# A change to a kernel

A Trainium2 kernel in Tile for eight cores. Each change is traced through the code before it is run; then its result is given, and at the end why.

## The inputs

From the reference program:

~~~python
kernel_name = 'mk_vit_tower_cls_d1_tok_img512_r4_650008'
~~~

The reference program's inputs, by name, type and shape, before any split over the cores:

~~~text
x: bfloat16 [64, 3, 224, 224]
cls_tok: bfloat16 [1, 1, 128]
L0_tok_W_main: bfloat16 [64, 768]
L0_tok_b_main: bfloat16 [64]
L0_tok_W_sx: bfloat16 [16, 768]
L0_tok_b_sx: bfloat16 [16]
L0_tok_W_sy: bfloat16 [16, 768]
L0_tok_b_sy: bfloat16 [16]
L0_tok_ln_g: bfloat16 [128]
L0_tok_ln_b: bfloat16 [128]
L0_attn_w_qkv: bfloat16 [384, 128]
L0_attn_w_proj: bfloat16 [128, 128]
L0_attn_b_proj: bfloat16 [128]
L0_ffn_router_w: bfloat16 [64, 128]
L0_ffn_bias: bfloat16 [64]
L0_ffn_shared_w_gate: bfloat16 [2, 64, 128]
L0_ffn_shared_w_up: bfloat16 [2, 64, 128]
L0_ffn_shared_w_down: bfloat16 [2, 128, 64]
L0_ffn_w_gate: bfloat16 [64, 64, 128]
L0_ffn_w_up: bfloat16 [64, 64, 128]
L0_ffn_w_down: bfloat16 [64, 128, 64]
~~~

## The kernel

This version passes the check below.

~~~python
import numpy as np
import ml_dtypes
import concourse.bass as bass
from concourse import mybir
BF = mybir.dt.bfloat16
F16 = mybir.dt.float16
F32 = mybir.dt.float32
AF = mybir.ActivationFunctionType
ALU = mybir.AluOpType
AX = mybir.AxisListType
PSUM = bass.MemoryType.PSUM
T = 394
S = 197
CAP = 2364.0
DELTA = 4.0
GROUP = [list(range(8))]
TS = (0, 98, 197, 295)
RS = (0, 98, 197, 295)
def input_shard_spec():
    return {}
def _consts():
    I = np.eye(128, dtype=np.float32)
    C = I - 1.0 / 128
    M = [C.copy()] + [np.zeros((128, 128), np.float32) for _ in range(4)]
    for o in range(16):
        M[1][80 + o] = C[64 + o]
        M[2][64 + o] = C[80 + o]
        M[3][112 + o] = C[96 + o]
        M[4][96 + o] = C[112 + o]
    sel = np.zeros((128, 128), np.float32)
    for r in range(128):
        sel[r // 2, r] = 1.0
    cn = np.zeros((128, 2), np.float32)
    cn[0:98, 0] = 1.0
    cn[0:99, 1] = 1.0
    R = np.zeros((128, 128), np.float32)
    R[:80, :80] = I[:80, :80]
    R[64:80, 80:96] = np.eye(16)
    R[96:112, 96:112] = np.eye(16)
    R[96:112, 112:128] = np.eye(16)
    M.append(R @ C)
    h = np.concatenate(M + [I, sel, cn], 1).astype(np.float16)
    ones = np.full((128, 128), 1.0 / 128, np.float32)
    b = np.concatenate([I, ones, np.ones((128, 32), np.float32)], 1).astype(ml_dtypes.bfloat16)
    f = np.zeros((128, 4), np.float32)
    f[:, 0] = 1e-5
    f[16::32, 1] = 1.0
    w = np.zeros((8, 8), np.float16)
    for p in range(8):
        w[p, :p] = 1.0
    return h, b, f, w
def kernel(tc, ins, outs):
    nc = tc.nc
    out = outs[0]
    with (
        tc.tile_pool(name="cst", bufs=1) as cst,
        tc.tile_pool(name="img", bufs=2) as img,
        tc.tile_pool(name="wk", bufs=4) as wk,
        tc.tile_pool(name="st", bufs=4) as st,
        tc.tile_pool(name="moe", bufs=3) as mo,
        tc.tile_pool(name="a2p", bufs=8) as a2p,
        tc.tile_pool(name="xp", bufs=3) as xp,
        tc.tile_pool(name="pep", bufs=3) as pep,
        tc.tile_pool(name="pgu", bufs=2, space=PSUM) as pgu,
        tc.tile_pool(name="pfr", bufs=4, space=PSUM) as pfr,
    ):
        _body(tc, nc, ins, out, cst, img, wk, st, mo, a2p, xp, pep, pgu, pfr)
def _body(tc, nc, ins, out, cst, img, wk, st, mo, a2p, xp, pep, pgu, pfr):
    V, A, P, G = nc.vector, nc.scalar, nc.tensor, nc.gpsimd
    pid = nc.sync.partition_id()
    def D(name):
        return ins[name][:]
    ch, cb, cf, cw = _consts()
    h_sb = cst.tile([128, 1026], F16, name="h_sb")
    b_sb = cst.tile([128, 288], BF, name="b_sb")
    f_sb = cst.tile([128, 4], F32, name="f_sb")
    wp_sb = cst.tile([8, 2], F16, name="wp_sb")
    wn = cst.tile([128, 2048], BF, name="wn")
    V.memset(wn[64:128, 0:768], 0.0)
    V.memset(wn[:, 768:1024], 0.0)
    V.memset(wn[:, 1792:2048], 0.0)
    xt = {}
    def load_x(q):
        t = xp.tile([128, 14, 224], BF, name=f"xt{q}", tag="xt")
        for i in range(2):
            for c in range(3):
                src = ins["x"][bass.ds(pid * 2 + (16 * q + i), 1), c, :, :]
                nc.sync.dma_start(
                    out=t[64 * i + 16 * c : 64 * i + 16 * c + 16],
                    in_=src.rearrange("o (ph py) x -> py (o ph) x", py=16),
                )
        xt[q] = t
    load_x(0)
    f2 = "o c y x -> o (c y x)"
    A.dma_start(out=b_sb[:], in_=nc.inline_tensor(cb, name="cb")[:])
    A.dma_start(out=wn[0:64, 0:768], in_=D("L0_tok_W_main").rearrange(f2) if len(ins["L0_tok_W_main"].shape) == 4 else D("L0_tok_W_main"))
    A.dma_start(out=wn[64:80, 0:768], in_=D("L0_tok_W_sx"))
    sy = D("L0_tok_W_sy").rearrange("o (c y) -> o c y", c=3)
    wn3 = wn[:, 0:768].rearrange("o (c y) -> o c y", c=3)
    A.dma_start(out=wn3[96:112, :, 128:256], in_=sy[:, :, 0:128])
    A.dma_start(out=wn3[112:128, :, 0:128], in_=sy[:, :, 128:256])
    G.dma_start(out=h_sb[:], in_=nc.inline_tensor(ch, name="ch")[:])
    G.dma_start(out=f_sb[:], in_=nc.inline_tensor(cf, name="cf")[:])
    A.preload_act_table_set("natural_log_exp_and_others")
    cwd = nc.inline_tensor(cw, name="cw")
    V.memset(wp_sb[:, 1:2], 1.0)
    M = [h_sb[:, 128 * k : 128 * k + 128] for k in range(6)]
    id16, sel = h_sb[:, 768:896], h_sb[0:64, 896:1024]
    idb, onesD, ones32 = b_sb[:, 0:128], b_sb[:, 128:256], b_sb[:, 256:288]
    epsc, onec = f_sb[:, 0:1], f_sb[:, 1:2]
    vec = cst.tile([128, 8], BF, name="vec")
    vecf = cst.tile([128, 8], F32, name="vecf")
    def col(ap):
        return ap.unsqueeze(1)
    V.memset(vec[:], 0.0)
    G.dma_start(out=vec[0:64, 0:1], in_=col(D("L0_tok_b_main")))
    G.dma_start(out=vec[64:80, 0:1], in_=col(D("L0_tok_b_sx")))
    G.dma_start(out=vec[96:112, 0:1], in_=col(D("L0_tok_b_sy")))
    G.dma_start(out=vec[:, 1:2], in_=col(D("L0_tok_ln_g")))
    G.dma_start(out=vec[:, 2:3], in_=col(D("L0_tok_ln_b")))
    G.dma_start(out=vec[:, 3:4], in_=col(D("L0_attn_b_proj")))
    G.dma_start(out=vec[:, 4:5], in_=D("cls_tok").rearrange("a b d -> d (a b)"))
    V.tensor_copy(out=vecf[:], in_=vec[:])
    qkv_n = cst.tile([128, 3, 128], BF, name="qkv_n")
    G.dma_start(out=qkv_n[:], in_=D("L0_attn_w_qkv").rearrange("(t o) d -> o t d", t=3))
    pr_n = cst.tile([128, 128], BF, name="pr_n")
    G.dma_start(out=pr_n[:], in_=D("L0_attn_w_proj"))
    rw_n = cst.tile([64, 128], BF, name="rw_n")
    G.dma_start(out=rw_n[:], in_=D("L0_ffn_router_w"))
    rb = cst.tile([100, 64], BF, name="rb")
    G.dma_start(out=rb[:], in_=D("L0_ffn_bias").partition_broadcast(100))
    load_x(1)
    load_x(2)
    wn3g = cst.tile([128, 2, 4, 128], BF, name="wn3g")
    wn3d = cst.tile([128, 64, 8], BF, name="wn3d")
    for t, n in enumerate(("gate", "up")):
        src = D("L0_ffn_w_" + n).rearrange("e (c h k) d -> c e h k d", c=8, h=2)[bass.ds(pid, 1)]
        for h_ in range(2):
            nc.sync.dma_start(out=wn3g[h_::2, t].rearrange("e k d -> e (k d)"), in_=src[:, :, h_].rearrange("o e k d -> (o e) (k d)"))
    nc.sync.dma_start(out=wn3d[:], in_=D("L0_ffn_w_down").rearrange("e d (c f) -> c d e f", c=8)[bass.ds(pid, 1)].rearrange("o d e f -> (o d) e f"))
    sh_n = cst.tile([128, 3, 128], BF, name="sh_n")
    for t, n in enumerate(("gate", "up")):
        nc.sync.dma_start(out=sh_n[:, t], in_=D("L0_ffn_shared_w_" + n).rearrange("e f d -> (e f) d"))
    nc.sync.dma_start(out=sh_n[:, 2].rearrange("d (e f) -> d e f", e=2), in_=D("L0_ffn_shared_w_down").rearrange("e d f -> d e f"))
    load_x(3)
    nc.sync.dma_start(out=wp_sb[:, 0:1], in_=cwd[bass.ds(pid, 1), :].rearrange("o r -> r o"))
    bc = cst.tile([128, 1], F32, name="bc")
    vec16 = cst.tile([128, 1], F16, name="vec16")
    V.tensor_copy(out=vec16[:], in_=vec[:, 0:1])
    def bank(dt=F32):
        return pfr.tile([128, 512 if dt == F32 else 1024], dt, name="pb", tag="pb")
    def bank2():
        return pgu.tile([128, 2, 512], F32, name="p2", tag="p2")
    wt = cst.tile([128, 16, 128], BF, name="wt")
    V.memset(wt[:], 0.0)
    wtp = [bank(BF), bank(BF)]
    V.tensor_copy(out=wn[:, 1024:1792], in_=wn[:, 0:768])
    wnv = wn[:].rearrange("o (y x) -> o y x", x=16)
    for px in range(16):
        P.transpose(wtp[px // 8][:, 128 * (px % 8) : 128 * (px % 8) + 128], wnv[:, :, px], idb)
    for k in range(2):
        v = wtp[k][:].rearrange("p (x o) -> p x o", o=128)
        V.tensor_copy(out=wt[:, 8 * k : 8 * k + 8, 0:64], in_=v[:, :, 0:64])
        A.copy(out=wt[:, 8 * k : 8 * k + 8, 96:128], in_=v[:, :, 96:128])
        if k == 0:
            A.copy(out=wt[:, 8:16, 64:80], in_=v[:, :, 64:80])
        else:
            A.copy(out=wt[:, 0:8, 80:96], in_=v[:, :, 64:80])
    pb = bank()
    P.matmul(pb[:, 0:1], M[5], vec16[:], start=True, stop=True)
    V.tensor_copy(out=bc[:], in_=pb[:, 0:1])
    wq = cst.tile([128, 128], BF, name="wq")
    wkz = cst.tile([128, 2, 4, 2, 16], BF, name="wkz")
    wv = cst.tile([128, 128], BF, name="wv")
    wpr = cst.tile([128, 128], BF, name="wpr")
    rwT = cst.tile([128, 64], BF, name="rwT")
    rbf = cst.tile([100, 64], F32, name="rbf")
    G.memset(wkz[:], 0.0)
    pb = bank(BF)
    for t in range(3):
        P.transpose(pb[:, 128 * t : 128 * t + 128], qkv_n[:, t, :], idb)
    P.transpose(pb[:, 384:512], pr_n[:], idb)
    P.transpose(pb[:, 512:576], rw_n[:], idb[0:64, 0:64])
    V.tensor_copy(out=wq[:], in_=pb[:, 0:128])
    kv4 = pb[:, 128:256].rearrange("o (j r d) -> o j r d", j=4, r=2)
    for r in range(2):
        V.tensor_copy(out=wkz[:, r, :, r], in_=kv4[:, :, r])
    A.copy(out=wv[:], in_=pb[:, 256:384])
    A.copy(out=wpr[:], in_=pb[:, 384:512])
    V.tensor_copy(out=rwT[:], in_=pb[:, 512:576])
    G.tensor_copy(out=rbf[:], in_=rb[:])
    wmy = cst.tile([128, 12, 128], BF, name="wmy")
    wall = cst.tile([128, 8, 12, 128], BF, name="wall")
    wsh = cst.tile([128, 3, 128], BF, name="wsh")
    def moe_weights():
        pa, pb = bank(BF), bank(BF)
        for t in range(2):
            for k in range(4):
                P.transpose(pa[:, 128 * (4 * t + k) : 128 * (4 * t + k) + 128], wn3g[:, t, k, :], idb)
        wdf = wn3d[:].rearrange("d e f -> d (e f)")
        for k in range(4):
            P.transpose(pb[:, 128 * k : 128 * k + 128], wdf[:, k::4], idb)
        for k in range(3):
            P.transpose(pb[:, 512 + 128 * k : 640 + 128 * k], sh_n[:, k, :], idb)
        V.tensor_copy(out=wmy[:, 0:8].rearrange("p b c -> p (b c)"), in_=pa[:])
        A.copy(out=wmy[:, 8:12].rearrange("p b c -> p (b c)"), in_=pb[:, 0:512])
        V.tensor_copy(out=wsh[:, 0:2].rearrange("p b c -> p (b c)"), in_=pb[:, 512:768])
        V.tensor_scalar(out=wsh[:, 2], in0=pb[:, 768:896], scalar1=0.5, scalar2=None, op0=ALU.mult)
        wf = wall[:].rearrange("p r b c -> p r (b c)")
        with tc.collective(replica_groups=GROUP, shared_outs=[wf], sems=1) as cc:
            (recv,) = cc.sems
            inc = cc.remote_dma_broadcast_einops(wf, wmy[:].rearrange("p b c -> p (b c)"), remote_sem=recv, repeat="R p f -> S p R f")
            cc.wait_inc(recv, inc, acquire=[wf])
    KP = 456
    qk = [cst.tile([128, 3, KP], F16, name=f"qk_{i}") for i in range(4)]
    v17 = [cst.tile([128, 4, 8, 17], F16, name=f"v17_{i}") for i in range(4)]
    hns = [cst.tile([128, KP], F16, name=f"hn_{i}") for i in range(4)]
    for i in range(4):
        G.memset(qk[i][:, :, T:KP], 0.0)
        G.memset(hns[i][:, T:KP], 0.0)
        G.memset(v17[i][:, :, :, 16:17], 1.0)
    ztot = cst.tile([128, 4, 2, 16], F32, name="ztot")
    zer = cst.tile([64, T], F16, name="zer")
    G.memset(zer[:], 0.0)
    onesr = h_sb[0:100, 1024:1026]
    allc = [cst.tile([8, 64], F16, name=f"allc{q}") for q in range(4)]
    KT = ((0, 128), (128, 69))
    def rstd_of(sq, n):
        pv = bank()
        P.matmul(pv[:, 0:n], onesD, sq, start=True, stop=True)
        ln = img.tile([128, T], F32, name="ln", tag="ln")
        A.activation(out=ln[:, 0:n], in_=pv[:, 0:n], func=AF.Ln, bias=epsc)
        rs = wk.tile([128, T], F16, name="rs", tag="rs")
        A.activation(out=rs[:, 0:n], in_=ln[:, 0:n], func=AF.Exp, scale=-0.5)
        return rs
    def center(src, dt, act=False):
        pc = bank()
        P.matmul(pc[:, 0:T], M[0], src, start=True, stop=True)
        hc = wk.tile([128, T], dt, name="hc", tag="hc" if dt == F16 else "hc32")
        V.tensor_copy(out=hc[:], in_=pc[:, 0:T])
        sq = wk.tile([128, T], BF, name="sq", tag="sq")
        if act:
            A.activation(out=sq[:], in_=pc[:, 0:T], func=AF.Square)
        else:
            G.tensor_tensor(out=sq[:], in0=hc[:], in1=hc[:], op=ALU.mult)
        return hc, sq
    res = {}
    exps = []
    def after_exps(ins):
        dep = mybir.DependencyInfo(mybir.DependencyClass.NoSync, mybir.DependencyReason.DATA)
        tc.add_manual_dep(ins.ins, exps[-1].ins.name, dep, reason="table set")
    def front(q):
        x = xt[q]
        pf = bank2()
        for px in range(16):
            for i in range(2):
                P.matmul(
                    pf[:, i, 0:196].rearrange("p (a b) -> p a b", a=14),
                    wt[64 * i : 64 * i + 48, px, :],
                    x[64 * i : 64 * i + 48, :, px::16],
                    start=px == 0,
                    stop=px == 15,
                    tile_position=(64 * i, 0),
                )
        fs = wk.tile([128, 2, 14, 14], F16, name="fs", tag="fs")
        V.tensor_copy(out=fs[:].rearrange("p i a b -> p i (a b)"), in_=pf[:, :, 0:196])
        yield 3.5
        pt = bank()
        ptv = pt[:, 0:392].rearrange("p (i a b) -> p i a b", i=2, a=14)
        for i in range(2):
            P.matmul(ptv[:, i], M[0], fs[:, i], start=True, stop=False)
            P.matmul(ptv[:, i, :, 0:13], M[1], fs[:, i, :, 1:14], start=False, stop=False)
            P.matmul(ptv[:, i, :, 1:14], M[2], fs[:, i, :, 0:13], start=False, stop=False)
            P.matmul(ptv[:, i, 0:13, :], M[3], fs[:, i, 1:14, :], start=False, stop=False)
            P.matmul(ptv[:, i, 1:14, :], M[4], fs[:, i, 0:13, :], start=False, stop=True)
        t0 = wk.tile([128, 392], F16, name="t0", tag="t0")
        V.tensor_scalar(out=t0[:], in0=pt[:, 0:392], scalar1=bc[:], scalar2=None, op0=ALU.add)
        sq = wk.tile([128, T], BF, name="sq", tag="sq")
        if q < 2:
            A.activation(out=sq[:, 0:392], in_=pt[:, 0:392], func=AF.Square, bias=bc[:])
        else:
            G.tensor_tensor(out=sq[:, 0:392], in0=t0[:], in1=t0[:], op=ALU.mult)
        yield 4.0
        rs = rstd_of(sq[:, 0:392], 392)
        t1 = wk.tile([128, 2, 196], F16, name="t1", tag="t1")
        V.tensor_tensor(out=t1[:].rearrange("p i n -> p (i n)"), in0=t0[:], in1=rs[:, 0:392], op=ALU.mult)
        h = wk.tile([128, 2, S], F16, name="h", tag="h")
        V.tensor_scalar(out=h[:, :, 1:S], in0=t1[:], scalar1=vecf[:, 1:2], scalar2=vecf[:, 2:3], op0=ALU.mult, op1=ALU.add)
        V.tensor_copy(out=h[:, :, 0], in_=vecf[:, 4:5].to_broadcast([128, 2]))
        hf = h[:].rearrange("p i n -> p (i n)")
        yield 2.3
        hn = hns[q]
        hc, sq = center(hf, F16, q < 2)
        yield 2.3
        rs = rstd_of(sq[:], T)
        V.tensor_tensor(out=hn[:, 0:T], in0=hc[:], in1=rs[:], op=ALU.mult)
        yield 2.2
        pa, pb = bank2(), bank2()
        P.matmul(pa[:, 0, 0:T], wq[:], hn[:, 0:T], start=True, stop=True)
        for r in range(2):
            P.matmul((pa[:, 1], pb[:, 0])[r][:, 0:T], wkz[:, r].rearrange("p j a d -> p (j a d)"), hn[:, 0:T], start=True, stop=True)
        for c in range(4):
            o = S * (c // 2) + 128 * (c % 2)
            P.matmul(pb[:, 1, 128 * c : 128 * c + 128], hn[:, o : o + 128], wv[:], start=True, stop=True)
        V.tensor_copy(out=qk[q][:, 0:2, 0:T], in_=pa[:, :, 0:T])
        V.tensor_copy(out=qk[q][:, 2, 0:T], in_=pb[:, 0, 0:T])
        V.tensor_copy(out=v17[q][:, :, :, 0:16], in_=pb[:, 1].rearrange("p (c h d) -> p c h d", c=4, d=16))
        yield 2.8
        ot = wk.tile([128, 2, 2, 8, 16], F16, name="ot", tag="ot")
        pes = [None, None]
        def scores(i, kt):
            k0, n = KT[kt]
            if kt == 0:
                pes[i] = pep.tile([128, 2, 8, 198], BF, name="pe", tag="pe")
            pe = pes[i]
            for jj in range(2):
                ps = bank2()
                for r in range(2):
                    for b in range(2):
                        j = 2 * jj + b
                        rw = slice(32 * j, 32 * j + 32)
                        P.matmul(ps[:, b, 198 * r : 198 * r + 198], qk[q][rw, 1 + r, S * i + k0 : S * i + k0 + 128], qk[q][rw, 0, S * i : S * i + 198], start=True, stop=True, tile_position=(32 * j, 0))
                A.activation(out=pe[0:n, kt, 4 * jj : 4 * jj + 4].rearrange("p (b r) s -> p b (r s)", b=2), in_=ps[0:n, :, 0:396], func=AF.Exp, scale=0.25)
        def outer(i):
            pe = pes[i]
            po = bank()
            for h_ in range(8):
                for qt in range(2):
                    o0 = 136 * qt + 17 * h_
                    for kt, (k0, n) in enumerate(KT):
                        P.matmul(po[:, o0 : o0 + 17], pe[0:n, kt, h_, 70 * qt : 70 * qt + 128], v17[q][0:n, 2 * i + kt, h_, :], start=kt == 0, stop=kt == 1)
            pov = po[:, 0:272].rearrange("p (c d) -> p c d", d=17)
            V.tensor_copy(out=ztot[:, q, i], in_=pov[:, :, 16])
            rz = wk.tile([128, 16], F32, name="rz", tag="rz")
            V.reciprocal(out=rz[:], in_=ztot[:, q, i])
            V.tensor_tensor(out=ot[:, i].rearrange("p t h d -> p (t h) d"), in0=pov[:, :, 0:16], in1=rz[:].unsqueeze(2).to_broadcast([128, 16, 16]), op=ALU.mult)
        scores(0, 0)
        yield 1.5
        scores(0, 1)
        yield 1.5
        scores(1, 0)
        yield 0.8
        outer(0)
        yield 0.8
        scores(1, 1)
        yield 2.0
        outer(1)
        yield 2.0
        pq = bank(F16)
        for i in range(2):
            for qt in (1, 0):
                c = 198 * i + 70 * qt
                P.transpose(pq[:, c : c + 128], ot[:, i, qt].rearrange("p h d -> p (h d)"), id16)
        o16 = wk.tile([128, 2, S], F16, name="o16", tag="o16")
        A.copy(out=o16[:], in_=pq[:, 0:396].rearrange("p (i s) -> p i s", i=2)[:, :, 0:S])
        yield 1.2
        pp = bank()
        P.matmul(pp[:, 0:T], wpr[:], o16[:].rearrange("p i s -> p (i s)"), start=True, stop=True)
        h2 = st.tile([128, T], F16, name="h2", tag="h2")
        V.scalar_tensor_tensor(out=h2[:], in0=pp[:, 0:T], scalar=vecf[:, 3:4], in1=hf, op0=ALU.add, op1=ALU.add)
        yield 1.0
        y = st.tile([128, T + 2], F16, name="y", tag="y")
        G.memset(y[:, T : T + 2], 0.0)
        hc, sq = center(h2[:], F32)
        yield 2.3
        rs = rstd_of(sq[:], T)
        V.tensor_tensor(out=y[:, 0:T], in0=hc[:], in1=rs[:], op=ALU.mult)
        yield 2.3
        pr = bank()
        for t in range(4):
            P.matmul(pr[0:100, 64 * t : 64 * t + 64], y[:, RS[t] : RS[t] + 100], rwT[:], start=True, stop=True)
        lg = wk.tile([100, 4, 64], F32, name="lg", tag="lg")
        V.tensor_tensor(out=lg[:], in0=pr[0:100, 0:256].rearrange("p (t e) -> p t e", t=4), in1=rbf[:].unsqueeze(1).to_broadcast([100, 4, 64]), op=ALU.add)
        m8 = wk.tile([100, 4, 8], F32, name="m8", tag="m8")
        for t in range(4):
            V.max(out=m8[:, t], in_=lg[:, t])
        gm = wk.tile([100, 2, 4, 64], F16, name="gm", tag="gm")
        em = wk.tile([100, 4, 64], F32, name="em", tag="em")
        G.tensor_tensor(out=em[:], in0=lg[:], in1=m8[:, :, 0:1].to_broadcast([100, 4, 64]), op=ALU.subtract)
        exps.append(A.activation(out=em[:], in_=em[:], func=AF.Exp))
        V.tensor_tensor(out=gm[:, 1], in0=lg[:], in1=m8[:, :, 5:6].to_broadcast([100, 4, 64]), op=ALU.is_ge)
        yield 2.5
        pc = bank()
        for t in range(4):
            P.matmul(pc[0:1, 0:64], onesr[:, t % 2 : t % 2 + 1], gm[:, 1, t], start=t == 0, stop=t == 3)
        cnt = wk.tile([1, 64], F16, name="cnt", tag="cnt")
        V.tensor_copy(out=cnt[:], in_=pc[0:1, 0:64])
        with tc.collective(replica_groups=GROUP, shared_outs=[allc[q][:]], sems=1) as cc:
            (recv,) = cc.sems
            inc = cc.remote_dma_broadcast_einops(allc[q][:], cnt[:], remote_sem=recv, repeat="R p f -> S (R p) f")
            cc.wait_inc(recv, inc, acquire=[allc[q][:]])
        yield "tail"
        den = wk.tile([100, 3, 4], F32, name="den", tag="den")
        V.tensor_reduce(out=den[:, 0], in_=em[:], axis=AX.X, op=ALU.add)
        G.tensor_tensor(out=em[:], in0=em[:], in1=gm[:, 1], op=ALU.mult)
        V.tensor_reduce(out=den[:, 1], in_=em[:], axis=AX.X, op=ALU.add)
        V.scalar_tensor_tensor(out=den[:, 1], in0=den[:, 0], scalar=1e-9, in1=den[:, 1], op0=ALU.mult, op1=ALU.add)
        V.reciprocal(out=den[:, 2], in_=den[:, 1])
        G.tensor_tensor(out=gm[:, 0], in0=em[:], in1=den[:, 2].unsqueeze(2).to_broadcast([100, 4, 64]), op=ALU.mult)
        yield 2.0
        pg = bank(F16)
        pgv = pg[0:64, 0:800].rearrange("p (s i n) -> p s i n", s=2, i=2)
        for s in (1, 0):
            for t in range(4):
                n = 98 + 2 * (t % 2)
                P.transpose(pgv[:, s, t // 2, 98 * (t % 2) : 98 * (t % 2) + n], gm[0:n, s, t, :], id16[0:n, 0:n])
        rk = img.tile([64, T], F32, name="rk", tag="rk")
        V.tensor_tensor_scan(out=rk[:, 0:S], data0=pgv[:, 1, 0, 0:S], data1=zer[:, 0:S], initial=0.0, op0=ALU.add, op1=ALU.add)
        V.tensor_tensor_scan(out=rk[:, S:T], data0=pgv[:, 1, 1, 0:S], data1=zer[:, 0:S], initial=rk[:, S - 1 : S], op0=ALU.add, op1=ALU.add)
        yield 2.0
        po = bank()
        for p in range(q + 1):
            P.matmul(po[0:64, 0:1], allc[p][:], wp_sb[:, 0:1] if p == q else wp_sb[:, 1:2], start=p == 0, stop=p == q)
        lim = wk.tile([64, 1], F32, name="lim", tag="lim")
        V.tensor_scalar(out=lim[:], in0=po[0:64, 0:1], scalar1=-1.0, scalar2=CAP, op0=ALU.mult, op1=ALU.add)
        gk = wk.tile([64, T], F16, name="gk", tag="gk")
        V.scalar_tensor_tensor(out=gk[:].rearrange("p (i n) -> p i n", i=2), in0=rk[:].rearrange("p (i n) -> p i n", i=2), scalar=lim[:], in1=pgv[:, 0, :, 0:S], op0=ALU.is_le, op1=ALU.mult)
        pgb = bank()
        P.matmul(pgb[:, 0:T], sel, gk[:], start=True, stop=True)
        gB = st.tile([128, T], BF, name="gB", tag="gB")
        V.tensor_copy(out=gB[:], in_=pgb[:, 0:T])
        res[q] = (h2, y, gB)
    obuf = cst.tile([99, 4, 4, 128], BF, name="obuf")
    ogat = [cst.tile([128, 8, 512], BF, name=f"ogat{i}") for i in range(2)]
    accs = {}
    def moe_up(q, k):
        h2, y, gB = res[q]
        ws = [wsh[:, t] for t in range(3)] if k == 0 else [wall[:, (k - 1) // 4, 4 * t + (k - 1) % 4] for t in range(3)]
        if k % 3 < 2:
            p2 = bank2()
            pG, pU = p2[:, 0], p2[:, 1]
        else:
            pG, pU = bank(), bank()
        P.matmul(pG[:, 0:T], ws[0], y[:, 0:T], start=True, stop=True)
        P.matmul(pU[:, 0:T], ws[1], y[:, 0:T], start=True, stop=True)
        s = mo.tile([128, T], BF, name="s", tag="s")
        A.activation(out=s[:], in_=pG[:, 0:T], func=AF.Silu)
        a1 = (a2p if k == 0 else mo).tile([128, T], BF, name="a1", tag="a2" if k == 0 else "a1")
        V.tensor_tensor(out=a1[:], in0=s[:], in1=pU[:, 0:T], op=ALU.mult)
        a2 = a1
        if k > 0:
            a2 = a2p.tile([128, T], BF, name="a2", tag="a2")
            e = V if k % 3 == 2 else G
            e.tensor_tensor(out=a2[:], in0=a1[:], in1=gB[:], op=ALU.mult)
        return ws[2], a2
    def moe_down(q, k, wd, a2):
        if k == 0:
            accs[q] = bank()
        P.matmul(accs[q][:, 0:T], wd, a2[:], start=k == 0, stop=k == 32)
    def moe_out(q):
        h2 = res[q][0]
        acc = accs[q]
        oT = mo.tile([128, T], BF, name="oT", tag="oT")
        V.tensor_tensor(out=oT[:], in0=acc[:, 0:T], in1=h2[:], op=ALU.add)
        po = bank(BF)
        for t in range(4):
            P.transpose(po[0:99, 128 * t : 128 * t + 128], oT[:, TS[t] : TS[t] + 99], idb)
        ob = obuf[:, q].rearrange("p t d -> p (t d)")
        A.copy(out=ob, in_=po[0:99, 0:512])
        og = ogat[q % 2][0:99]
        with tc.collective(replica_groups=GROUP, shared_outs=[og], sems=1) as cc:
            (recv,) = cc.sems
            inc = cc.remote_dma_broadcast_einops(og, ob, remote_sem=recv, repeat="R p f -> S p R f")
            cc.wait_inc(recv, inc, acquire=[og])
        of = out[:, :, :].rearrange("b s d -> (b s) d")[q * 3152 : (q + 1) * 3152].rearrange("(r s) d -> s r d", r=8)
        for t in range(4):
            o = t % 2
            n = 98 if o == 0 else 99
            nc.sync.dma_start(out=of[TS[t] : TS[t] + n], in_=og[0:n, :, 128 * t : 128 * t + 128])
    fr = [front(q) for q in range(4)]
    vt = [DELTA * q for q in range(4)]
    tails = []
    manual = {mybir.EngineType.PE, mybir.EngineType.Activation}
    with tc.manual_schedule(engines=manual):
        live = set(range(4))
        prepared = False
        while live:
            if not prepared and min(vt[i] for i in live) >= 14.0:
                moe_weights()
                prepared = True
            q = min(live, key=lambda i: vt[i])
            d = next(fr[q])
            if d == "tail":
                live.discard(q)
            else:
                vt[q] += d
        def run_tail(q, n):
            for _ in range(n):
                next(fr[q], None)
        run_tail(0, 9)
        LAG = 5
        pend = []
        for q in range(4):
            for k in range(33):
                pend.append((q, k) + moe_up(q, k))
                if q < 3 and k in (6, 14, 22):
                    run_tail(q + 1, 1 if k < 22 else 9)
                if len(pend) > LAG:
                    e = pend.pop(0)
                    moe_down(*e)
                    if e[1] == 32:
                        moe_out(e[0])
        for e in pend:
            moe_down(*e)
        moe_out(3)
~~~

## The check

Each version is built for the chip and then run in the instruction-level simulator with its race detector on. The run must end, and the outputs must be finite and agree with the reference within bounds. A version can fail by a data race, a semaphore race, a deadlock, NaN or inf, wrong values, a read of memory that it has not written, or a refusal by the build. The simulator fills memory that was never written with NaN and refuses most reads of bytes that still belong to an earlier tile. Tile gives a tile its slot at its first write; tiles of one tag take their slots in the order in which the code first writes them, while other ready work may be reordered; a deadlock over slots is found when the kernel is built.

## Change 1, to the kernel above

~~~diff
--- before.py
+++ after.py
@@ -245,10 +245,7 @@
             G.tensor_tensor(out=sq[:], in0=hc[:], in1=hc[:], op=ALU.mult)
         return hc, sq
     res = {}
-    exps = []
-    def after_exps(ins):
-        dep = mybir.DependencyInfo(mybir.DependencyClass.NoSync, mybir.DependencyReason.DATA)
-        tc.add_manual_dep(ins.ins, exps[-1].ins.name, dep, reason="table set")
+    scored = [0]
     def front(q):
         x = xt[q]
         pf = bank2()
@@ -295,16 +292,15 @@
         rs = rstd_of(sq[:], T)
         V.tensor_tensor(out=hn[:, 0:T], in0=hc[:], in1=rs[:], op=ALU.mult)
         yield 2.2
-        pa, pb = bank2(), bank2()
-        P.matmul(pa[:, 0, 0:T], wq[:], hn[:, 0:T], start=True, stop=True)
-        for r in range(2):
-            P.matmul((pa[:, 1], pb[:, 0])[r][:, 0:T], wkz[:, r].rearrange("p j a d -> p (j a d)"), hn[:, 0:T], start=True, stop=True)
+        for t, w in enumerate((wq[:], wkz[:, 0], wkz[:, 1])):
+            pa = bank()
+            P.matmul(pa[:, 0:T], w if t == 0 else w.rearrange("p j a d -> p (j a d)"), hn[:, 0:T], start=True, stop=True)
+            V.tensor_copy(out=qk[q][:, t, 0:T], in_=pa[:, 0:T])
+        pb = bank()
         for c in range(4):
             o = S * (c // 2) + 128 * (c % 2)
-            P.matmul(pb[:, 1, 128 * c : 128 * c + 128], hn[:, o : o + 128], wv[:], start=True, stop=True)
-        V.tensor_copy(out=qk[q][:, 0:2, 0:T], in_=pa[:, :, 0:T])
-        V.tensor_copy(out=qk[q][:, 2, 0:T], in_=pb[:, 0, 0:T])
-        V.tensor_copy(out=v17[q][:, :, :, 0:16], in_=pb[:, 1].rearrange("p (c h d) -> p c h d", c=4, d=16))
+            P.matmul(pb[:, 128 * c : 128 * c + 128], hn[:, o : o + 128], wv[:], start=True, stop=True)
+        V.tensor_copy(out=v17[q][:, :, :, 0:16], in_=pb[:].rearrange("p (c h d) -> p c h d", c=4, d=16))
         yield 2.8
         ot = wk.tile([128, 2, 2, 8, 16], F16, name="ot", tag="ot")
         pes = [None, None]
@@ -343,6 +339,7 @@
         outer(0)
         yield 0.8
         scores(1, 1)
+        scored[0] += 2
         yield 2.0
         outer(1)
         yield 2.0
@@ -362,9 +359,13 @@
         y = st.tile([128, T + 2], F16, name="y", tag="y")
         G.memset(y[:, T : T + 2], 0.0)
         hc, sq = center(h2[:], F32)
-        yield 2.3
+        yield (2.3, "V3")
         rs = rstd_of(sq[:], T)
         V.tensor_tensor(out=y[:, 0:T], in0=hc[:], in1=rs[:], op=ALU.mult)
+        res[f"y{q}"] = y
+        res[f"h{q}"] = h2
+        gB = st.tile([128, T], BF, name="gB", tag="gB")
+        res[f"g{q}"] = gB
         yield 2.3
         pr = bank()
         for t in range(4):
@@ -376,10 +377,8 @@
             V.max(out=m8[:, t], in_=lg[:, t])
         gm = wk.tile([100, 2, 4, 64], F16, name="gm", tag="gm")
         em = wk.tile([100, 4, 64], F32, name="em", tag="em")
-        G.tensor_tensor(out=em[:], in0=lg[:], in1=m8[:, :, 0:1].to_broadcast([100, 4, 64]), op=ALU.subtract)
-        exps.append(A.activation(out=em[:], in_=em[:], func=AF.Exp))
         V.tensor_tensor(out=gm[:, 1], in0=lg[:], in1=m8[:, :, 5:6].to_broadcast([100, 4, 64]), op=ALU.is_ge)
-        yield 2.5
+        yield 1.5
         pc = bank()
         for t in range(4):
             P.matmul(pc[0:1, 0:64], onesr[:, t % 2 : t % 2 + 1], gm[:, 1, t], start=t == 0, stop=t == 3)
@@ -389,7 +388,9 @@
             (recv,) = cc.sems
             inc = cc.remote_dma_broadcast_einops(allc[q][:], cnt[:], remote_sem=recv, repeat="R p f -> S (R p) f")
             cc.wait_inc(recv, inc, acquire=[allc[q][:]])
-        yield "tail"
+        yield (2.0, "X")
+        G.tensor_tensor(out=em[:], in0=lg[:], in1=m8[:, :, 0:1].to_broadcast([100, 4, 64]), op=ALU.subtract)
+        A.activation(out=em[:], in_=em[:], func=AF.Exp)
         den = wk.tile([100, 3, 4], F32, name="den", tag="den")
         V.tensor_reduce(out=den[:, 0], in_=em[:], axis=AX.X, op=ALU.add)
         G.tensor_tensor(out=em[:], in0=em[:], in1=gm[:, 1], op=ALU.mult)
@@ -397,7 +398,7 @@
         V.scalar_tensor_tensor(out=den[:, 1], in0=den[:, 0], scalar=1e-9, in1=den[:, 1], op0=ALU.mult, op1=ALU.add)
         V.reciprocal(out=den[:, 2], in_=den[:, 1])
         G.tensor_tensor(out=gm[:, 0], in0=em[:], in1=den[:, 2].unsqueeze(2).to_broadcast([100, 4, 64]), op=ALU.mult)
-        yield 2.0
+        yield 3.0
         pg = bank(F16)
         pgv = pg[0:64, 0:800].rearrange("p (s i n) -> p s i n", s=2, i=2)
         for s in (1, 0):
@@ -415,16 +416,15 @@
         V.tensor_scalar(out=lim[:], in0=po[0:64, 0:1], scalar1=-1.0, scalar2=CAP, op0=ALU.mult, op1=ALU.add)
         gk = wk.tile([64, T], F16, name="gk", tag="gk")
         V.scalar_tensor_tensor(out=gk[:].rearrange("p (i n) -> p i n", i=2), in0=rk[:].rearrange("p (i n) -> p i n", i=2), scalar=lim[:], in1=pgv[:, 0, :, 0:S], op0=ALU.is_le, op1=ALU.mult)
+        yield 1.0
         pgb = bank()
         P.matmul(pgb[:, 0:T], sel, gk[:], start=True, stop=True)
-        gB = st.tile([128, T], BF, name="gB", tag="gB")
         V.tensor_copy(out=gB[:], in_=pgb[:, 0:T])
-        res[q] = (h2, y, gB)
     obuf = cst.tile([99, 4, 4, 128], BF, name="obuf")
     ogat = [cst.tile([128, 8, 512], BF, name=f"ogat{i}") for i in range(2)]
     accs = {}
     def moe_up(q, k):
-        h2, y, gB = res[q]
+        y, gB = res[f"y{q}"], res[f"g{q}"]
         ws = [wsh[:, t] for t in range(3)] if k == 0 else [wall[:, (k - 1) // 4, 4 * t + (k - 1) % 4] for t in range(3)]
         if k % 3 < 2:
             p2 = bank2()
@@ -448,7 +448,7 @@
             accs[q] = bank()
         P.matmul(accs[q][:, 0:T], wd, a2[:], start=k == 0, stop=k == 32)
     def moe_out(q):
-        h2 = res[q][0]
+        h2 = res[f"h{q}"]
         acc = accs[q]
         oT = mo.tile([128, T], BF, name="oT", tag="oT")
         V.tensor_tensor(out=oT[:], in0=acc[:, 0:T], in1=h2[:], op=ALU.add)
@@ -467,39 +467,68 @@
             o = t % 2
             n = 98 if o == 0 else 99
             nc.sync.dma_start(out=of[TS[t] : TS[t] + n], in_=og[0:n, :, 128 * t : 128 * t + 128])
-    fr = [front(q) for q in range(4)]
-    vt = [DELTA * q for q in range(4)]
-    tails = []
-    manual = {mybir.EngineType.PE, mybir.EngineType.Activation}
-    with tc.manual_schedule(engines=manual):
-        live = set(range(4))
-        prepared = False
-        while live:
-            if not prepared and min(vt[i] for i in live) >= 14.0:
-                moe_weights()
-                prepared = True
-            q = min(live, key=lambda i: vt[i])
-            d = next(fr[q])
-            if d == "tail":
-                live.discard(q)
-            else:
-                vt[q] += d
-        def run_tail(q, n):
-            for _ in range(n):
-                next(fr[q], None)
-        run_tail(0, 9)
-        LAG = 5
-        pend = []
+    LAG = 5
+    OUT_LAG = 5
+    step = [0]
+    def moe_all():
+        pend, outs_due = [], []
         for q in range(4):
             for k in range(33):
                 pend.append((q, k) + moe_up(q, k))
-                if q < 3 and k in (6, 14, 22):
-                    run_tail(q + 1, 1 if k < 22 else 9)
                 if len(pend) > LAG:
                     e = pend.pop(0)
                     moe_down(*e)
                     if e[1] == 32:
-                        moe_out(e[0])
+                        outs_due.append((step[0] + OUT_LAG, e[0]))
+                if outs_due and outs_due[0][0] <= step[0]:
+                    moe_out(outs_due.pop(0)[1])
+                step[0] += 1
+                yield 0.62
         for e in pend:
             moe_down(*e)
         moe_out(3)
+    fr = [front(q) for q in range(4)]
+    nxt = [None] * 4
+    vt = [DELTA * q for q in range(4)]
+    RESUME = {(1, "X"): 12, (2, "V3"): 12, (3, "V3"): 12, (2, "X"): 40, (3, "X"): 40}
+    manual = {mybir.EngineType.PE, mybir.EngineType.Activation}
+    with tc.manual_schedule(engines=manual):
+        live = set(range(4))
+        parked = {}
+        prepared = started = False
+        moe_gen, mvt = moe_all(), None
+        moe_live = True
+        while live or parked or moe_live:
+            if not prepared and (min(vt[i] for i in live) if live else 99) >= 14.0:
+                moe_weights()
+                prepared = True
+            if not started and scored[0] == 8 and "y0" in res:
+                started, mvt = True, max(vt[i] for i in live) if live else 0.0
+            for q in list(parked):
+                if step[0] >= parked[q]:
+                    del parked[q]
+                    live.add(q)
+                    vt[q] = mvt - 0.01 * (4 - q)
+            cand = [(vt[i], i) for i in live]
+            if started and moe_live:
+                cand.append((mvt, 4))
+            if not cand:
+                break
+            v, q = min(cand)
+            if q == 4:
+                d = next(moe_gen, None)
+                if d is None:
+                    moe_live = False
+                else:
+                    mvt += d
+                continue
+            d = next(fr[q], None)
+            if d is None:
+                live.discard(q)
+                continue
+            if isinstance(d, tuple):
+                d, nm = d
+                if (q, nm) in RESUME:
+                    live.discard(q)
+                    parked[q] = RESUME[(q, nm)]
+            vt[q] += d
~~~

### Trace

1. The hunks, in order.
 - `exps` and `after_exps` go; `scored = [0]` comes.
 - QKV: two `bank2()` tiles (pool `pgu`, tag p2) become four `bank()` tiles (pool `pfr`, tag pb), evacuated one at a time into `qk[q][:, t, 0:T]` and `v17[q]`.
 - `scored[0] += 2` after `scores(1, 1)`.
 - The centre of `h2` yields `(2.3, "V3")`. After `y`, `res["y0"]`, `res["h0"]`, `res["g0"]` (and likewise for each q) are set, and the `gB` tile is created there (pool st, 4 slots).
 - The `em` subtract and Exp move behind the count broadcast, after `yield (2.0, "X")`.
 - The tail yields become 3.0, 2.0 and a new 1.0, and the copy into `gB` is the last segment.
 - `moe_up` and `moe_out` read the new keys.
 - The driver becomes one loop over fronts and the generator `moe_all`, chosen by virtual time, with `RESUME` parking.

2. QKV hunk. For t = 0 the operand is `wq[:]`, [128,128]. For t = 1, 2 `wkz[:, r]` is [128,4,2,16], flattened by "p j a d -> p (j a d)" to 128 columns. Each output is 394 fp32 = 1576 bytes, inside one 2 KiB bank. The V matmuls write four 128-column blocks, 512 fp32 = 2048 bytes, exactly one bank. Each uses `start=True, stop=True` and nothing accumulates, so a later start clearing the bank's written-bits harms nothing: the Trainium skill's PSUM page says such a clear touches the bits, not the data. The contents of `qk` and `v17` are as before. Closed.

3. Moved `em`. `lg` and `m8` are wk tiles with 4 slots, one per front, so the X park evicts none of them. `em` is written whole by the G subtract before Exp reads it, and `den` follows. `gm[:, 1]` is written before the count matmul. Closed.

4. New names. `res["y0"]` is set after the `V.tensor_tensor(out=y[:, 0:T], ...)` that fills columns 0:394, and `G.memset` fills the last two. `h2` is written two segments earlier. `gB` differs: at `res[f"g{q}"] = gB` only the tile object exists. Its only writer is `V.tensor_copy(out=gB[:], in_=pgb[:, 0:T])` at the end of the front. Does that writer come before the first `moe_up` that multiplies by `gB`? Formerly `res[q] = (h2, y, gB)` followed the copy, and `run_tail(0, 9)` exhausted front 0 before the first `moe_up`. That ordering has gone, so the driver must supply it.

5. Virtual times of front 0, summed from the yields. Patch matmul 0; pt 3.5; t1 7.5; centre 9.8; hn 12.1; QKV 14.3; scores(0,0) 17.1; scores(0,1) 18.6; scores(1,0) 20.1; outer(0) 20.9; scores(1,1) 21.7; outer(1) 23.7; pq 25.7; pp 26.9; centre of h2 27.9; y 30.2; router 32.5; counts 34.0; em/den 36.0; pg and scan 39.0; lim/gk 41.0; gB copy 42.0. Front q is shifted by `DELTA * q` = 4q. No `RESUME` key has q = 0, so front 0 never parks or jumps.

6. When does the MoE start? The test is `scored[0] == 8 and "y0" in res`. Each front adds 2 in its scores(1,1) segment, the last being front 3 at 12 + 21.7 = 33.7. `y0` is set at 30.2. After front 3's segment the live times are: front 0 at 34.0 (router done at 32.5), front 1 at 34.2 (its centre of h2 ran at 31.9), front 2 at 33.7 or 34.9 depending on the rounding of a tie, front 3 at 33.7 + 2.0 = 35.7. So `mvt = max(...)` = 35.7 on either side of the tie.

7. The loop from there. Front 0's counts run at 34.0, and the others run up to 35.7. `next(moe_gen)` at 35.7 is step 0, `moe_up(0, 0)`. There k == 0, so it reads `y` and `wsh`, and `a2 = a1`; no `gB` is touched. `mvt` becomes 36.32. Front 0's em segment at 36.0 goes first, putting `vt[0]` at 39.0. The next candidates are fronts 1–3 below 36.32, then the generator at 36.32: `moe_up(0, 1)`.

8. `moe_up(0, 1)`: k > 0, k % 3 = 1, so `e = G`, and `e.tensor_tensor(out=a2[:], in0=a1[:], in1=gB[:], op=ALU.mult)` is traced. `gB` is `res["g0"]`, whose copy is due at 42.0. Steps 2 to 5 follow at 36.94, 37.56, 38.18 and 38.80, all before front 0's pg segment at 39.0. Through k = 10 at 41.90 the multiplies are traced ahead of the copy; about ten precede it.

9. Could Tile put the copy first anyway? It derives RAW and WAR from the order in which instructions are traced. A read traced before the only write has no producer to wait for; the later copy becomes a write after that read. `manual_schedule` names PE and Activation, while the reader here is on G and the copy on V, but free reordering of ready work cannot reverse that dependence. Could the bytes be valid from elsewhere? Tag gB in `st` has exactly four tiles, one per q, and none is written before this read. No memset covers it.

10. Consequence. Tile gives a slot at the first write, and this tile has none when it is first read. The read therefore meets either an unplaced tile or bytes that nothing wrote. If it ran on, the simulator's NaN would reach `a2` and then `accs[0]`, but the read itself is the earlier fault. No schedule avoids it.

11. Later fronts. Front 1 resumes at step 12 just before `mvt`; its remaining delays are 3.0 + 2.0 + 1.0 = 6.0, about ten moe steps, so `gB1` is copied near step 22 and first needed at step 34. Front 2 leaves its V3 park at step 12, parks again at X until step 40, and finishes near step 50, ahead of step 67. Front 3 is needed at step 100. Those three hold; only q = 0 is early.

12. PSUM slots. The acc holds one pb bank from step 5, `pg` one from scan to gk, and k % 3 == 2 takes two, four in all at that moment. `OUT_LAG` lets two accs live side by side for a few steps. That is tight but shows no certain cycle in the printed lines. Remote sends keep one receive semaphore per collective. These are possible troubles at most.

13. Forecast: the certain fault is the multiply by `gB` of front 0 at `moe_up(0, 1)`, traced at virtual time 36.32 while the only write is traced at 42.0. It ranks above any slot pressure, and the expected failure is a read of memory that was never written. The alternatives are a refusal at build or a slot deadlock, should the builder object first.

Verdict before the run: it reads memory that it has not written, or goes out of bounds (chance of passing: 4 in 100).

### Result

The version read memory that it had not written, or went out of bounds.

~~~text
concourse.bass_interp.WorkerFailure: Worker process crashed during simulation: 1 (exit code 1), 2 (exit code 1), 3 (exit code 1), 5 (exit code 1), 6 (exit code 1), 7 (exit code 1), 8 (exit code 1)
Worker 1 raised RuntimeError: Attempt to read data for sbuf tensor gB_1061 (id: 125) accessed memory that's uninitialized
(The other workers' errors are in this exception's `raised`, and on stderr.)
~~~

## Trying a fix

Steps 4 to 10 found this: worker 1's uninitialized SBUF tensor gB_1061 is front 0's `gB`, multiplied at `moe_up(0, 1)` before its copy. A repair must delay the start, not merely publish the tile; publishing `g0` after the copy and testing it supplies that order.

~~~diff
--- before.py
+++ after.py
@@ -366,5 +366,4 @@
         res[f"h{q}"] = h2
         gB = st.tile([128, T], BF, name="gB", tag="gB")
-        res[f"g{q}"] = gB
         yield 2.3
         pr = bank()
@@ -421,4 +420,5 @@
         P.matmul(pgb[:, 0:T], sel, gk[:], start=True, stop=True)
         V.tensor_copy(out=gB[:], in_=pgb[:, 0:T])
+        res[f"g{q}"] = gB
     obuf = cst.tile([99, 4, 4, 128], BF, name="obuf")
     ogat = [cst.tile([128, 8, 512], BF, name=f"ogat{i}") for i in range(2)]
@@ -503,5 +503,5 @@
                 moe_weights()
                 prepared = True
-            if not started and scored[0] == 8 and "y0" in res:
+            if not started and scored[0] == 8 and "g0" in res:
                 started, mvt = True, max(vt[i] for i in live) if live else 0.0
             for q in list(parked):
~~~

Front 0 ends at 42.0 with the others parked, so `mvt` starts at 0.0 and each resume rebases `vt`. The copies for fronts 1 to 3 still precede steps 34, 67 and 100. The remaining risk is PSUM: at step 47 one acc and the `pg` tiles of fronts 2 and 3 hold three pb banks while `pG` and `pU` want two. `pU` can follow `pG` once Silu has read it, so a deadlock is possible but less likely. Chance of passing: 77 in 100.

The patched version passed the check.

The run confirms the start order; it was not run on a chip. The patch cures the fault: the start now implies front 0's copy. It gives up tracing `moe_up(0, 0)`, which reads no `gB`, among front 0's last segments. The try's "must delay the start" is too strict: holding back only `moe_up(0, 1)` until the copy is traced would also give the order. Fronts 1 to 3 still rely on their `RESUME` counts. The forecast's step 47 pressure did not become a deadlock, but the result does not show how `pU` got its bank.

## Why change 1 failed

The rule comes from the code and the message: a read traced before a tile's only write waits for nothing.

A chip would be harmed by the failing version: the early products would use whatever lay in SBUF, as the later copy is only a write after those reads. That harm was not run.

The trace in hindsight. The forecast was right, and step 8 decided it. Recounting gives the same sums: 35.7 + 0.62·10 = 41.90, so ten multiplies precede the copy. Step 11's margins for the other fronts hold as well.

One detail of step 7 is false, without effect on the forecast: front 2's centre of `h2`, at 35.9, goes before front 0's em segment at 36.0. After that segment no front is left below 36.32, since front 2 is parked, front 1 stands at 36.5 and front 3 at 37.7.

Step 12 counts too few banks. Fronts 2 and 3 resume together at step 40, so at step 47 (q = 1, k = 14) one acc, two `pg` tiles, `pG` and `pU` come to five in code order, against four slots. This need not deadlock, since Silu can release `pG` before `pU` is written, and the patched version passed with the same pools, `RESUME` and `OUT_LAG`.

The result settles step 10's doubt between an unplaced tile and unwritten bytes: the read met uninitialised memory at run time, so the build accepted the kernel.

To carry over. When a change publishes a tile object before its writer is traced and swaps a fixed order for a start condition, check, for every tile the consumer reads and not just one of them, that the write it needs is traced before the read.
